# A change to a kernel

A Trainium2 kernel in raw Bass. Each change is traced through the code before it is run; then its result is given, and at the end why.

## The inputs

From the reference program:

~~~python
kernel_name = 'mk_early_fusion_embed_d1_tok_img512_r4_d51876'
~~~

The reference program's inputs, by name, type and shape:

~~~text
x: float32 [64, 96, 96, 3]
x_txt: int32 [64, 32]
L0_tok_conv_w: float32 [16, 16, 15, 128]
L0_tok_conv_b: float32 [128]
L0_tok_gamma: float32 [128]
L0_tok_beta: float32 [128]
L0_tok_dense_w: float32 [128, 128]
L0_tok_dense_b: float32 [128]
L0_txt_bin_embeddings: float32 [51, 128]
L0_txt_w1: float32 [1, 128]
L0_txt_b1: float32 [128]
L0_txt_w2: float32 [128, 128]
L0_txt_b2: float32 [128]
L0_attn_expand: float32 [128, 544]
L0_attn_project: float32 [256, 128]
L0_attn_position_bias_mult: float32 []
L0_ffn_gamma: float32 [128]
L0_ffn_beta: float32 [128]
L0_ffn_Wd: float32 [64, 128, 128]
L0_ffn_spline_bases: float32 [64, 128, 16]
L0_ffn_spline_slopes: float32 [64, 128, 16]
L0_ffn_Wu: float32 [64, 128, 128]
L0_ffn_scale: float32 [64]
~~~

## The kernel

This version passes the check below. Parts that the changes do not touch are left out, as marked.

~~~python
from contextlib import ExitStack
import numpy as np
import concourse.bass as bass
from concourse import mybir
F32 = mybir.dt.float32
BF16 = mybir.dt.bfloat16
I32 = mybir.dt.int32
ALU = mybir.AluOpType
ACT = mybir.ActivationFunctionType
AX = mybir.AxisListType
P = 128
D = 128
B = 64
IMG = 96
PATCH = 16
CH = 3
GRID_W = IMG // PATCH
S_IMG = GRID_W * GRID_W
S_TXT = 32
S = S_IMG + S_TXT
N = B * S
GB = 4
NG = B // GB
GI = GB * S_IMG
HI = GI // 2
GT = GB * S_TXT
GS = GB * S
WIN = PATCH + 2
KCH = 8
KP = (WIN * WIN - 4) * CH // KCH
BINS = 51
NB = BINS - 1
QK = 16
KOFF = 32
E = 64
CL = 8
TPC = E // CL
GRID = 16
T = N // P
TT = 2 * P
NT2 = N // TT
ST = 32
NTILE = -(-(E + (N - E) // ST) // 8) * 8
TI = 8
SI = TI * ST
NI = NTILE // TI
SLOTS = NTILE * ST
WROW = 2 * D + 2 * GRID
SIG_C = E // NG
EPS_TOK = 1e-3
EPS = 1e-5
HUGE = 3.0e38
RING = 4
WR = 4
ROW = 2 * D + 2
TOK, SCL = 2 * D, 2 * D + 1
def fixed(g):
    return isinstance(g, int)
def pipelined(eng, n, stages, unroll=2):
    stages = sorted(stages, key=lambda at: -at[0])
    depth = stages[0][0]
    head = -(-(depth + unroll) // unroll) * unroll
    rest = (n - head) // unroll * unroll + head
    def peeled(i):
        for lag, stage in stages:
            if 0 <= i - lag < n:
                stage(i - lag, (i - lag) % unroll)
    for i in range(head):
        peeled(i)
    with eng.Fori(head // unroll, rest // unroll) as turn:
        for u in range(unroll):
            for lag, stage in stages:
                stage(turn * unroll + (u - lag), (u - lag) % unroll)
    for i in range(rest, n + depth):
        peeled(i)
def free_again(eng, sem, g, slots):
    if not fixed(g) or g >= slots:
        eng.wait_ge(sem, g - slots + 1)
def spread_to(ap, dim, count):
    ap = ap.unsqueeze(dim)
    return ap.broadcast_to([count if i == dim else n for i, n in enumerate(ap.shape)])
def build(nc, t, out):
    with ExitStack() as ctx:
        def sb(name, shape, dt=F32):
            return ctx.enter_context(nc.sbuf_tensor(name, shape, dt))
        def sem(name):
            return ctx.enter_context(nc.semaphore(name))
        bank = [ctx.enter_context(nc.psum_tensor(f"bank{i}", [P, 512], F32)) for i in range(8)]
        slots = nc.dram_tensor("slots", (SLOTS, ROW), F32).ap()
        ident = sb("ident", [P, P])
        centre = sb("centre", [P, P])
        c128 = sb("c128", [P, 2])
        before = sb("before", [P, P], BF16)
        upto = sb("upto", [E, E], BF16)
        ones_bf = sb("ones_bf", [P, P], BF16)
        tie = sb("tie", [P, E])
        tile_no = sb("tile_no", [E, NTILE])
        rel = sb("rel", [S, S])
        causal = sb("causal", [S, S])
# ... lines 100 to 106 left out
        bins = sb("bins", [BINS, D])
        x_col = sb("x_col", [GT, NG], I32)
        is0 = sb("is0", [GT, NG])
        not0 = sb("not0", [GT, NG])
# ... lines 111 to 120 left out
        h2T = sb("h2T", [P, N])
        x_txt = h2T[:, 0:B * S_TXT].bitcast(I32)
        ctr1 = h2T
        ctr2 = nxT
# ... lines 125 to 132 left out
        LOOK = 2 * GRID // 2 * SI
# ... lines 134 to 145 left out
        keys = sb("keys", [P, 2, 2 * E])
        best = sb("best", [P, 2, 2])
        small = sb("small", [P, 2, 8])
        sig_sum = sb("sig_sum", [P, E])
        sig_tile = sb("sig_tile", [P, E])
        sig_clsum = sb("sig_clsum", [P, CL])
        sig_cl = sb("sig_cl", [P, CL])
        w_tile = sb("w_tile", [P, E], BF16)
        w_cl = sb("w_cl", [P, E], BF16)
        cnt = sb("cnt", [P, E], BF16)
        tot_i = sb("tot_i", [E, 2], I32)
        ntile = sb("ntile", [E, 2], BF16)
        ends = sb("ends", [E, 1])
        started = sb("started", [E, NTILE], BF16)
        owner = sb("owner", [P, NTILE], I32)
        base = sb("base", [P, E])
        slot_f = sb("slot_f", [P, T])
        slot_i = sb("slot_i", [P, T], I32)
        token_no = sb("token_no", [P, T], I32)
        scaled = sb("scaled", [P, 2, 2 * E])
        wts = sb("wts", [P, WR, TI, WROW])
        rows_in = sb("rows_in", [P, WR, 2, ROW])
        blank = rows_in[:, :, :, :].rearrange("p r a c -> p (r a) c")
        rows_out = sb("rows_out", [P, 2, 2, D])
        bits = h2T[:, 0:4 * SI].bitcast(I32).rearrange("p (b n) -> p b n", n=SI)
        plus1 = h2T[:, 4 * SI:5 * SI]
        cell_at = h2T[:, 5 * SI:6 * SI]
        below = h2T[:, 6 * SI:7 * SI]
        inside = h2T[:, 7 * SI:8 * SI]
        s_ld = {k: sem(f"ld_{k}") for k in ("const", "text", "image", "attn", "route")}
        s_patch = [sem(f"patch{i}") for i in range(RING)]
        names = """conv_used fold_done fold_step setup_step mask_ready
            hid_ready enc_mm enc_ready sim_mm top_ready exp_ready prob_step prob_ready pt_mm pt_ready
            emb_mm emb_ready txt_cols
            conv_mm conv_ready ctr_mm ctr_ready var_mm root_ready recip_ready spread_mm norm_ready
            dense_mm img_ready bias_mm bias_ready
            ctr1_mm ctr1_ready var1_mm root1_ready recip1_ready spread1_mm x1_ready nx1_ready hx_ready
            pre_mm gate_ready
            qk_mm q_ready k_ready lin_mm loc_ready vT_ready vt_mm v_ready s_mm soft_step sum_step shifted_ready
            expd_ready p_ready pp_mm pp_ready av_mm at_ready out_mm h2_ready
            ctr2_mm ctr2_ready var2_mm root2_ready recip2_ready spread2_mm x2_ready res_ready xf_ready sign_ready
            turn_mm xf_out res_out score_mm key_step choice_ready
            sig_used sig_red sig_step sig_ready
            cnt_ready scan_ready place_step route_mm route_dve owner_ready slots_ready zero_set zero_filled scattered scale_step
            turn3_mm x3_ready h3_mm cell_ready fill_ready wait_carried look_step spline_ready y_mm y_ready
            row_ready row_waited scale_ready numbered blank_set""".split()
        s = {name: sem(name) for name in names}
        s_sig = [sem(f"sig{i}") for i in range(WR)]
        s_rows = [sem(f"rows{i}") for i in range(WR)]
        s_wts = [sem(f"wts{i}") for i in range(WR)]
        s_stored = [sem(f"stored{i}") for i in range(WR)]
        COLS = dict(w1=0, b1=1, b2=2, conv_b=3, tok_gamma=4, tok_beta=5, dense_b=6, ffn_gamma=7, ffn_beta=8)
        def col(name):
            return cols[:, COLS[name]:COLS[name] + 1]
        def cols_of(g, width):
            return bass.ds(g * width, width)
        sig_buf = wts[:, :, 0:SIG_C, 0:D]
        block = ctx.enter_context(nc.Block())
        @block.sync
        def _(sp):
            sp.dma_start(x_txt[:, :], t["x_row"].partition_broadcast(P)).then_inc(s_ld["text"], 16)
            for name, dst in (("cols", cols), ("w2", w2), ("bins_t", bins_t), ("x_col", x_col), ("bins", bins)):
                sp.dma_start(dst[:, :], t[name]).then_inc(s_ld["text"], 16)
            sp.dma_start(ident[:, :], t["ident"]).then_inc(s_ld["const"], 16)
            sp.dma_start(centre[:, :], t["centre"]).then_inc(s_ld["const"], 16)
            sp.dma_start(c128[:, :], t["c128"]).then_inc(s_ld["const"], 16)
            sp.dma_start(eps[:, :], t["eps"]).then_inc(s_ld["const"], 16)
            sp.dma_start(w5, t["w5"]).then_inc(s_ld["image"], 16)
            sp.dma_start(dense[:, :], t["dense"]).then_inc(s_ld["image"], 16)
            def load_sig(c):
                if c >= WR:
                    sp.wait_ge(s["sig_red"], c - WR + 1)
                sp.dma_start(sig_buf[:, c % WR],
                             t["packs"][c * SIG_C:(c + 1) * SIG_C, :, 0:D].rearrange("e p h -> p e h")
                             ).then_inc(s_sig[c % WR], 16)
            for c in range(WR):
                load_sig(c)
            for g in range(NG):
                if g == RING:
                    for c in range(WR, NG):
                        load_sig(c)
                if g >= RING:
                    sp.wait_ge(s["conv_mm"], g - RING + 1)
                sp.dma_start(patches[:, g % RING], t["patches"][g]).then_inc(s_patch[g % RING], 16)
            sp.wait_ge(s["owner_ready"], 1)
            sp.wait_ge(s["sig_red"], NG)
            def load_packs(g, par):
                free_again(sp, s["y_mm"], g, WR)
                for j in range(TI):
                    e = sp.value_load(owner[0:1, bass.ds(g * TI + j, 1)], min_val=0, max_val=E - 1)
                    sp.dma_start(wts[:, par, j, :], t["packs"][bass.ds(e, 1)].rearrange("e p w -> (e p) w")
                                 ).then_inc(s_wts[par], 16)
            def load_rows(g, par):
                if fixed(g) and g == 0:
                    sp.wait_ge(s["scattered"], 16 * T)
                if not fixed(g) or g >= WR:
                    sp.wait_ge(s_stored[par], (g - par) * (32 // WR))
                sp.dma_start(rows_in[:, par],
                             slots[bass.ds(g * SI, SI), :].rearrange("(a p) c -> p a c", p=P)
                             ).then_inc(s_rows[par], 16)
            pipelined(sp, NI, [(0, load_packs), (1, load_rows)], unroll=WR)
            for k in range(WR):
                sp.wait_ge(s_stored[k], 32 * len(range(k, NI, WR)))
        @block.gpsimd
        def _(pool):
            for name, dst in (("before", before), ("upto", upto), ("ones_bf", ones_bf), ("tie", tie),
                              ("tile_no", tile_no), ("token_no", token_no)):
                pool.dma_start(dst[:, :], t[name]).then_inc(s_ld["route"], 16)
            pool.dma_start(scale_row[:, :], t["scale"].partition_broadcast(P)).then_inc(s_ld["route"], 16)
            pool.wait_ge(s_ld["image"], 32)
            for k in range(1, 5):
                if k > 1:
                    pool.wait_ge(s["fold_step"], k - 1)
                pool.tensor_tensor(w5[:, 0, :], w5[:, 0, :], w5[:, k, :], ALU.add
                                   ).then_inc(s["fold_step"] if k < 4 else s["fold_done"], 1)
            def add_norm(g, par):
                pool.wait_ge(s["x1_ready"], g + 1)
                here = hT[:, cols_of(g, TT)]
                pool.tensor_tensor(here, here, s_d[:, par, 0:TT], ALU.add).then_inc(s["hx_ready"], 1)
            pipelined(pool, NT2, [(3, add_norm)])
            pool.memset(blank, 0.0).then_inc(s["zero_set"], 1)
            pool.wait_ge(s["zero_set"], 1)
            pool.memset(blank[:, :, TOK:TOK + 1].bitcast(I32), N).then_inc(s["blank_set"], 1)
            pool.wait_ge(s["blank_set"], 1)
            some = P * 2 * WR
            for c in range(0, SLOTS, some):
                n = min(some, SLOTS - c)
                pool.dma_start(slots[c:c + n, :].rearrange("(p a) c -> p a c", p=P),
                               blank[:, 0:n // P, :]).then_inc(s["zero_filled"], 16)
            n_zero = -(-SLOTS // some)
            def add_res(g, par):
                pool.wait_ge(s["x2_ready"], g + 1)
                free_again(pool, s["turn_mm"], g, 2)
                pool.tensor_tensor(s_e[:, par, 0:TT], h2T[:, cols_of(g, TT)], s_d[:, par, 0:TT],
                                   ALU.add).then_inc(s["res_ready"], 1)
            pipelined(pool, NT2, [(4, add_res)])
            pool.wait_ge(s["zero_filled"], 16 * n_zero)
            pool.wait_ge(s["slots_ready"], 1)
            pool.wait_ge(s["res_out"], NT2)
            pool.wait_ge(s["scale_ready"], NT2)
            pool.wait_ge(s["numbered"], 1)
            for i in range(T):
                pool.indirect_dma_start(slots[:, :], bass.IndirectOffsetOnAxis(ap=slot_i[:, i:i + 1], axis=0),
                                        rows[:, i, :], None).then_inc(s["scattered"], 16)
            def store(g, par):
                pool.wait_ge(s["y_ready"], 2 * g + 2)
                here = rows_out[:, par % 2]
                pool.tensor_tensor(here, here, rows_in[:, par, :, D:2 * D], ALU.add).then_inc(s["row_ready"], 1)
                pool.wait_ge(s["row_ready"], g + 1)
                pool.sem_inc(s["row_waited"], 1)
                for a in range(2):
                    pool.indirect_dma_start(
                        out[:, :], bass.IndirectOffsetOnAxis(ap=rows_in[:, par, a, TOK:TOK + 1].bitcast(I32), axis=0),
                        here[:, a, :], None, bounds_check=N - 1, oob_is_err=False).then_inc(s_stored[par], 16)
            pipelined(pool, NI, [(2, store)], unroll=WR)
        @block.scalar
        def _(act):
            for name, dst in (("rel", rel), ("causal", causal), ("veil", veil), ("expand", expand)):
                act.dma_start(dst[:, :], t[name]).then_inc(s_ld["attn"], 16)
            act.dma_start(project[:, :, :], t["project"]).then_inc(s_ld["attn"], 16)
            act.dma_start(pbm[:, :], t["pbm"].partition_broadcast(P)).then_inc(s_ld["attn"], 16)
            act.wait_ge(s_ld["text"], 16 * 6)
            def hidden(g, par):
                free_again(act, s["enc_mm"], g, 2)
                act.activation(s_a[:, par, 0:GT], x_txt[:, cols_of(g, GT)], ACT.Relu, bias=col("b1"),
                               scale=col("w1")).then_inc(s["hid_ready"], 1)
            def encoded(g, par):
                act.wait_ge(s["enc_mm"], g + 1)
                free_again(act, s["sim_mm"], g, 2)
                act.activation(s_b[:, par, 0:GT], bank[0][:, 0:GT], ACT.Identity, bias=col("b2")
                               ).then_inc(s["enc_ready"], 1)
            def exps(g, par):
                act.wait_ge(s["top_ready"], g + 1)
                free_again(act, s["prob_ready"], g, 2)
                act.activation(s_c[:, par, 0:NB], bank[4 + par][:, 0:NB], ACT.Exp, bias=small[:, par, 0:1],
                               accum_out=small[:, par, 1:2]).then_inc(s["exp_ready"], 1)
            def embedded(g, par):
                act.wait_ge(s["emb_mm"], g + 1)
                act.activation(hT[:, cols_of(g, GS)].rearrange("p (b s) -> p b s", s=S)[:, :, S_IMG:S],
                               bank[3][:, 0:GT].rearrange("p (b s) -> p b s", s=S_TXT), ACT.Copy
                               ).then_inc(s["emb_ready"], 1)
            pipelined(act, NG, [(0, hidden), (1, encoded), (3, exps), (5, embedded)])
            def conv_out(g, par):
                act.wait_ge(s["conv_mm"], g + 1)
                free_again(act, s["ctr_mm"], g, 2)
                act.activation(s_a[:, par, 0:GI], bank[0][:, 0:GI], ACT.Identity, bias=col("conv_b")
                               ).then_inc(s["conv_ready"], 1)
            def centred(g, par):
                act.wait_ge(s["ctr_mm"], g + 1)
                free_again(act, s["norm_ready"], g, 2)
                act.activation(s_b[:, par, 0:GI], bank[1][:, 0:GI], ACT.Copy).then_inc(s["ctr_ready"], 1)
                act.activation(s_c[:, par, 0:GI], bank[1][:, 0:GI], ACT.Square).then_inc(s["ctr_ready"], 1)
            def root(g, par):
                act.wait_ge(s["var_mm"], g + 1)
                free_again(act, s["recip_ready"], g, 2)
                act.activation(roots[0:HI, par, 0:2], bank[2][0:HI, 0:2], ACT.Sqrt, bias=eps[0:HI, 0:1]
                               ).then_inc(s["root_ready"], 1)
            def image_out(g, par):
                act.wait_ge(s["dense_mm"], g + 1)
                act.activation(hT[:, cols_of(g, GS)].rearrange("p (b s) -> p b s", s=S)[:, :, 0:S_IMG],
                               bank[4][:, 0:GI].rearrange("p (b s) -> p b s", s=S_IMG), ACT.Identity,
                               bias=dense_bias[:, 0:1]).then_inc(s["img_ready"], 1)
# ... lines 348 to 350 left out
            act.wait_ge(s_ld["const"], 16 * 4)
            pipelined(act, NG, [(0, conv_out), (1, centred), (2, root), (4, image_out)])
            def centred1(g, par):
                act.wait_ge(s["ctr1_mm"], g + 1)
                act.activation(ctr1[:, cols_of(g, TT)], bank[0][:, 0:TT], ACT.Copy).then_inc(s["ctr1_ready"], 1)
                free_again(act, s["var1_mm"], g, 2)
                act.activation(s_c[:, par, 0:TT], bank[0][:, 0:TT], ACT.Square).then_inc(s["ctr1_ready"], 1)
            def root1(g, par):
                act.wait_ge(s["var1_mm"], g + 1)
                free_again(act, s["recip1_ready"], g, 2)
                v = bank[1][:, 0:2]
                act.activation(roots[:, par, 0:2], v, ACT.Sqrt, bias=eps[:, 1:2]).then_inc(s["root1_ready"], 1)
                act.activation(roots[:, par, 2:4], v, ACT.Sqrt, bias=eps[:, 2:3], scale=1.0 + EPS
                               ).then_inc(s["root1_ready"], 1)
            pipelined(act, NT2, [(0, centred1), (1, root1)])
            def gates(g, par):
                act.wait_ge(s["pre_mm"], g + 1)
                act.activation(gate_loc[:, cols_of(g, GS)], bank[4 + par][:, 0:GS], ACT.Gelu
                               ).then_inc(s["gate_ready"], 1)
                act.activation(gate_v[:, cols_of(g, GS)], bank[6 + par][:, 0:GS], ACT.Gelu
                               ).then_inc(s["gate_ready"], 1)
            pipelined(act, NG, [(0, gates)])
            def q_out(g, par):
                act.wait_ge(s["qk_mm"], g + 1)
                free_again(act, s["s_mm"], g, 2)
                act.activation(s_a[0:QK, par], bank[0][0:QK, 0:GS], ACT.Copy).then_inc(s["q_ready"], 1)
            def v_out(g, par):
                act.wait_ge(s["vt_mm"], g + 1)
                free_again(act, s["av_mm"], g, 2)
                act.activation(s_v[0:S, par], bank[3][0:S, :], ACT.Copy).then_inc(s["v_ready"], 1)
            def soft_exp(g, par):
                act.wait_ge(s["shifted_ready"], g + 1)
                act.activation(s_d[0:S, par], s_d[0:S, par], ACT.Exp).then_inc(s["expd_ready"], 1)
            def p_out(g, par):
                act.wait_ge(s["pp_mm"], g + 1)
                free_again(act, s["av_mm"], g, 2)
                act.activation(s_c[0:S, par], bank[5][0:S, 0:GS], ACT.Copy).then_inc(s["pp_ready"], 1)
            def attended(g, par):
                act.wait_ge(s["av_mm"], g + 1)
                free_again(act, s["out_mm"], g, 2)
                act.activation(s_e[:, par], bank[6][:, 0:GS], ACT.Copy).then_inc(s["at_ready"], 1)
            pipelined(act, NG, [(0, q_out), (2, soft_exp), (3, v_out), (4, p_out), (5, attended)])
            def centred2(g, par):
                act.wait_ge(s["ctr2_mm"], g + 1)
                act.activation(ctr2[:, cols_of(g, TT)], bank[0][:, 0:TT], ACT.Copy).then_inc(s["ctr2_ready"], 1)
                free_again(act, s["var2_mm"], g, 2)
                act.activation(s_c[:, par, 0:TT], bank[0][:, 0:TT], ACT.Square).then_inc(s["ctr2_ready"], 1)
            def root2(g, par):
                act.wait_ge(s["var2_mm"], g + 1)
                free_again(act, s["recip2_ready"], g, 2)
                v = bank[1][:, 0:2]
                act.activation(roots[:, par, 0:2], v, ACT.Sqrt, bias=eps[:, 1:2]).then_inc(s["root2_ready"], 1)
                act.activation(roots[:, par, 2:4], v, ACT.Sqrt, bias=eps[:, 2:3], scale=1.0 + EPS
                               ).then_inc(s["root2_ready"], 1)
            def affine(g, par):
                act.wait_ge(s["x2_ready"], g + 1)
                free_again(act, s["turn_mm"], g, 2)
                act.activation(s_c2[:, par], s_xn[:, par], ACT.Identity, bias=col("ffn_beta"),
                               scale=col("ffn_gamma")).then_inc(s["xf_ready"], 1)
                act.wait_ge(s["xf_ready"], g + 1)
                act.activation(signs[:, par], s_c2[:, par], ACT.Sign).then_inc(s["sign_ready"], 1)
            def turned(g, par):
                act.wait_ge(s["turn_mm"], g + 1)
                pair = rows[:, bass.ds(g * 2, 2), :]
                act.activation(pair[:, :, 0:D], bank[4][:, 0:TT].rearrange("p (i d) -> p i d", d=D), ACT.Copy
                               ).then_inc(s["xf_out"], 1)
                act.activation(pair[:, :, D:2 * D], bank[5][:, 0:TT].rearrange("p (i d) -> p i d", d=D), ACT.Copy
                               ).then_inc(s["res_out"], 1)
            s_xn = s_v[:, :, 0:TT]
            s_c2 = s_a[:, :, 0:TT]
            pipelined(act, NT2, [(0, centred2), (1, root2), (4, affine), (6, turned)])
            def x_out(g, par):
                act.wait_ge(s["turn3_mm"], g + 1)
                free_again(act, s["h3_mm"], g, 2)
                act.activation(s_a[:, par % 2, 0:SI], bank[0][:, 0:SI], ACT.Copy).then_inc(s["x3_ready"], 1)
            def cell(g, par):
                act.wait_ge(s["h3_mm"], g + 1)
                free_again(act, s["spline_ready"], g, 2)
                act.activation(s_b[:, par % 2, 0:SI], bank[1][:, 0:SI], ACT.Sigmoid).then_inc(s["cell_ready"], 1)
            def fill(g, par):
                for a in range(2):
                    tab = wts[:, par, :, 2 * D + a * GRID:2 * D + (a + 1) * GRID:2]
                    act.activation(look[:, par % 2, a].rearrange("p k (j n) -> p k j n", n=ST),
                                   spread_to(tab.rearrange("p j k -> p k j"), 3, ST),
                                   ACT.Copy).then_inc(s["fill_ready"], 1)
            def y_out(g, par):
                act.wait_ge(s["y_mm"], g + 1)
                if not fixed(g) or g >= 2:
                    before_last = (par - 2) % WR
                    act.wait_ge(s_stored[before_last], (g - 2 - before_last) * (32 // WR) + 32)
                for a in range(2):
                    act.activation(rows_out[:, par % 2, a], bank[2][:, a * D:(a + 1) * D], ACT.Copy,
                                   scale=rows_in[:, par, a, SCL:SCL + 1]).then_inc(s["y_ready"], 1)
            pipelined(act, NI, [(0, x_out), (0, cell), (0, fill), (2, y_out)], unroll=WR)
        @block.tensor
        def _(pe):
            def mm(o, l, r, start=True, stop=True):
                return pe.matmul(o, l, r, start=start, stop=stop)
            pe.wait_ge(s_ld["text"], 16 * 6)
            pe.wait_ge(s_ld["const"], 16 * 4)
            def encode(g, par):
                pe.wait_ge(s["hid_ready"], g + 1)
                free_again(pe, s["enc_ready"], g, 1)
                mm(bank[0][:, 0:GT], w2[:, :], s_a[:, par, 0:GT]).then_inc(s["enc_mm"], 1)
            def similar(g, par):
                pe.wait_ge(s["enc_ready"], g + 1)
                free_again(pe, s["exp_ready"], g, 2)
                mm(bank[4 + par][:, 0:NB], s_b[:, par, 0:GT], bins_t[:, :]).then_inc(s["sim_mm"], 1)
            def turn_p(g, par):
                pe.wait_ge(s["prob_ready"], g + 1)
                free_again(pe, s["pt_ready"], g, 1)
                pe.transpose(bank[2][:, 0:GT], s_d[:, par, 0:P], ident[:, :]).then_inc(s["pt_mm"], 1)
            def embed(g, par):
                pe.wait_ge(s["pt_ready"], g + 1)
                free_again(pe, s["emb_ready"], g, 1)
                mm(bank[3][:, 0:GT], bins[:, :], s_e[0:BINS, par, 0:GT]).then_inc(s["emb_mm"], 1)
            pipelined(pe, NG, [(0, encode), (2, similar), (4, turn_p), (5, embed)])
            pe.wait_ge(s_ld["image"], 32)
            pe.wait_ge(s["emb_ready"], NG)
# ... lines 470 to 472 left out
            def conv(g, par):
                r = par % RING
                pe.wait_ge(s_patch[r], (g - par) * (16 // RING) + 16)
                free_again(pe, s["conv_ready"], g, 1)
                for k in range(KCH):
                    last = mm(bank[0][:, 0:GI], folded[:, k, :], patches[:, r, k, :], k == 0, k == KCH - 1)
                last.then_inc(s["conv_mm"], 1)
            def centre_y(g, par):
                pe.wait_ge(s["conv_ready"], g + 1)
                if not fixed(g) or g >= 1:
                    pe.wait_ge(s["ctr_ready"], 2 * g)
                mm(bank[1][:, 0:GI], centre[:, :], s_a[:, par % 2, 0:GI]).then_inc(s["ctr_mm"], 1)
            def variance(g, par):
                pe.wait_ge(s["ctr_ready"], 2 * g + 2)
                free_again(pe, s["root_ready"], g, 1)
                for j in range(2):
                    last = mm(bank[2][0:HI, j:j + 1], s_c[:, par % 2, j * HI:(j + 1) * HI], c128[:, 0:1])
                last.then_inc(s["var_mm"], 1)
            def spread(g, par):
                pe.wait_ge(s["recip_ready"], g + 1)
                free_again(pe, s["norm_ready"], g, 1)
                for j in range(2):
                    last = mm(bank[3][:, j * HI:(j + 1) * HI],
                              recips[0:HI, par % 2, j:j + 1].broadcast_to([HI, P]), ident[0:HI, 0:HI])
                last.then_inc(s["spread_mm"], 1)
            def dense_mm(g, par):
                pe.wait_ge(s["norm_ready"], g + 1)
                free_again(pe, s["img_ready"], g, 1)
                mm(bank[4][:, 0:GI], dense[:, :], s_d[:, par % 2, 0:GI]).then_inc(s["dense_mm"], 1)
            pipelined(pe, NG, [(0, conv), (1, centre_y), (2, variance), (3, spread), (4, dense_mm)], unroll=RING)
            pe.wait_ge(s["img_ready"], NG)
            def centre_h(g, par):
                if not fixed(g) or g >= 1:
                    pe.wait_ge(s["ctr1_ready"], 2 * g)
                mm(bank[0][:, 0:TT], centre[:, :], hT[:, cols_of(g, TT)]).then_inc(s["ctr1_mm"], 1)
            def variance1(g, par):
                pe.wait_ge(s["ctr1_ready"], 2 * g + 2)
                if not fixed(g) or g >= 1:
                    pe.wait_ge(s["root1_ready"], 2 * g)
                for j in range(2):
                    last = mm(bank[1][:, j:j + 1], s_c[:, par, j * P:(j + 1) * P], c128[:, 0:1])
                last.then_inc(s["var1_mm"], 1)
# ... lines 515 to 525 left out
            def gate_mm(g, par):
                if not fixed(g) or g >= 2:
                    pe.wait_ge(s["gate_ready"], 2 * g - 2)
                mm(bank[4 + par][:, 0:GS], expand[:, 2 * P:3 * P], nxT[:, cols_of(g, GS)])
                mm(bank[6 + par][:, 0:GS], expand[:, 3 * P:4 * P], nxT[:, cols_of(g, GS)]
                   ).then_inc(s["pre_mm"], 1)
# ... lines 532 to 555 left out
            def turn_probs(g, par):
                pe.wait_ge(s["p_ready"], g + 1)
                free_again(pe, s["pp_ready"], g, 1)
                for j in range(GB):
                    at = slice(j * S, (j + 1) * S)
                    last = pe.transpose(bank[5][0:S, at], s_g[0:S, par, at], ident[0:S, 0:S])
                last.then_inc(s["pp_mm"], 1)
# ... lines 563 to 570 left out
            def project_mm(g, par):
                pe.wait_ge(s["at_ready"], g + 1)
                free_again(pe, s["h2_ready"], g, 1)
                mm(bank[7][:, 0:GS], project[:, 0, :], gate_loc[:, cols_of(g, GS)], True, False)
                mm(bank[7][:, 0:GS], project[:, 1, :], s_e[:, par], False, True).then_inc(s["out_mm"], 1)
            pipelined(pe, NG, [(0, qk_lin), (2, values_scores), (4, turn_probs), (5, attend), (6, project_mm)])
            pe.wait_ge(s["h2_ready"], NG)
            pe.wait_ge(s["sig_ready"], 1)
            def centre_2(g, par):
                if not fixed(g) or g >= 1:
                    pe.wait_ge(s["ctr2_ready"], 2 * g)
                mm(bank[0][:, 0:TT], centre[:, :], h2T[:, cols_of(g, TT)]).then_inc(s["ctr2_mm"], 1)
            def variance2(g, par):
                pe.wait_ge(s["ctr2_ready"], 2 * g + 2)
                if not fixed(g) or g >= 1:
                    pe.wait_ge(s["root2_ready"], 2 * g)
                for j in range(2):
                    last = mm(bank[1][:, j:j + 1], s_c[:, par, j * P:(j + 1) * P], c128[:, 0:1])
                last.then_inc(s["var2_mm"], 1)
# ... lines 590 to 597 left out
            def turn_score(g, par):
# ... lines 599 to 601 left out
                free_again(pe, s["res_out"], g, 1)
                if not fixed(g) or g >= 1:
                    pe.wait_ge(s["key_step"], 2 * g - 1)
                for j in range(2):
                    at = slice(j * P, (j + 1) * P)
                    mm(bank[6][:, j * E:(j + 1) * E], signs[:, par, at], w_cl[:, :], True, False)
                    mm(bank[6][:, j * E:(j + 1) * E], signs[:, par, at], w_tile[:, :], False, True
                       ).then_inc(s["score_mm"], 1)
                for j in range(2):
                    at = slice(j * P, (j + 1) * P)
                    pe.transpose(bank[4][:, at], s_a[:, par, at], ident[:, :])
                    last = pe.transpose(bank[5][:, at], s_e[:, par, at], ident[:, :])
                last.then_inc(s["turn_mm"], 1)
            pipelined(pe, NT2, [(0, centre_2), (1, variance2), (3, spread2), (5, turn_score)])
            pe.wait_ge(s["cnt_ready"], 1)
            pe.wait_ge(s_ld["route"], 16 * 7)
            mm(bank[0][0:E, 0:1], cnt[:, :], ones_bf[:, 0:1]).then_inc(s["route_mm"], 1)
            pe.wait_ge(s["route_dve"], 3)
            mm(bank[1][:, 0:E], ntile[:, 1:2].broadcast_to([E, P]), before[0:E, 0:E], True, False)
            mm(bank[1][:, 0:E], before[:, :], cnt[:, :], False, True)
            mm(bank[2][0:E, 0:1], upto[:, :], ntile[:, 0:1]).then_inc(s["route_mm"], 1)
            pe.wait_ge(s["route_dve"], 5)
            mm(bank[3][:, 0:NTILE], ones_bf[0:E, :], started[:, :]).then_inc(s["route_mm"], 1)
            pe.wait_ge(s["res_out"], NT2)
            def turn_rows(g, par):
                pe.wait_ge(s_rows[par], (g - par) * (16 // WR) + 16)
                free_again(pe, s["x3_ready"], g, 1)
                for a in range(2):
                    last = pe.transpose(bank[0][:, a * P:(a + 1) * P], rows_in[:, par, a, 0:D], ident[:, :])
                last.then_inc(s["turn3_mm"], 1)
            def down(g, par):
                pe.wait_ge(s_wts[par], (g - par) * (16 * TI // WR) + 16 * TI)
                pe.wait_ge(s["x3_ready"], g + 1)
                free_again(pe, s["cell_ready"], g, 1)
                for j in range(TI):
                    at = slice(j * ST, (j + 1) * ST)
                    last = mm(bank[1][:, at], wts[:, par, j, 0:D], s_a[:, par % 2, at])
                last.then_inc(s["h3_mm"], 1)
            def up(g, par):
                pe.wait_ge(s["spline_ready"], g + 1)
                if not fixed(g) or g >= 1:
                    pe.wait_ge(s["y_ready"], 2 * g)
                for j in range(TI):
                    a, q = j // 4, j % 4
                    last = mm(bank[2][q * ST:(q + 1) * ST, a * D:(a + 1) * D],
                              s_c[:, par % 2, j * ST:(j + 1) * ST], wts[:, par, j, D:2 * D])
                last.then_inc(s["y_mm"], 1)
            pipelined(pe, NI, [(0, turn_rows), (0, down), (2, up)], unroll=WR)
        @block.vector
        def _(dve):
            dve.wait_ge(s_ld["text"], 16 * 6)
            dve.tensor_scalar(is0[:, :], x_col[:, :], 0.0, None, ALU.is_equal).then_inc(s["setup_step"], 1)
            dve.tensor_scalar(not0[:, :], x_col[:, :], 0.0, None, ALU.not_equal).then_inc(s["setup_step"], 1)
            dve.wait_ge(s["setup_step"], 2)
            dve.memset(s_d[:, :, BINS:P], 0.0).then_inc(s["setup_step"], 1)
            dve.wait_ge(s["setup_step"], 3)
            def top(g, par):
                dve.wait_ge(s["sim_mm"], g + 1)
                dve.tensor_reduce(small[:, par, 0:1], bank[4 + par][:, 0:NB], AX.X, ALU.max, negate=True
                                  ).then_inc(s["top_ready"], 1)
            def probs(g, par):
                dve.wait_ge(s["exp_ready"], g + 1)
                free_again(dve, s["pt_mm"], g, 2)
# ... lines 665 to 670 left out
            def p_out(g, par):
                dve.wait_ge(s["pt_mm"], g + 1)
                free_again(dve, s["emb_mm"], g, 2)
                dve.tensor_copy(s_e[0:BINS, par, 0:GT], bank[2][0:BINS, 0:GT]).then_inc(s["pt_ready"], 1)
            def sum_wd(g, par):
                dve.wait_ge(s_sig[par], (g - par) * (16 // WR) + 16)
                dve.tensor_reduce(sig_sum[:, bass.ds(g * SIG_C, SIG_C)], sig_buf[:, par], AX.X, ALU.add
                                  ).then_inc(s["sig_red"], 1)
            pipelined(dve, NG, [(2, lambda g, par: top(g, par % 2)), (3, lambda g, par: probs(g, par % 2)),
                                (4, lambda g, par: p_out(g, par % 2)), (4, sum_wd)], unroll=WR)
            dve.wait_ge(s["sig_red"], NG)
            def sign_of(dst, src, scratch):
                n = sign_of.n
                dve.tensor_scalar(scratch, src, 0.0, None, ALU.is_lt).then_inc(s["sig_step"], 1)
                dve.tensor_scalar(dst, src, 0.0, None, ALU.is_gt).then_inc(s["sig_step"], 1)
                dve.wait_ge(s["sig_step"], n + 2)
                dve.tensor_tensor(dst, dst, scratch, ALU.subtract).then_inc(s["sig_step"], 1)
                dve.wait_ge(s["sig_step"], n + 3)
                sign_of.n = n + 4
# ... lines 690 to 695 left out
            sign_of(sig_cl[:, :], sig_clsum[:, :], scr[:, 0:CL])
            dve.tensor_scalar(w_tile[:, :], sig_tile[:, :], float(TPC), None, ALU.mult).then_inc(s["sig_step"], 1)
            dve.tensor_scalar(w_cl[:, :].rearrange("p (c j) -> p c j", j=TPC),
                              spread_to(sig_cl[:, :], 2, TPC), CL * 4096.0, None, ALU.mult
                              ).then_inc(s["sig_ready"], 1)
            dve.wait_ge(s["sig_ready"], 1)
# ... lines 702 to 708 left out
            def recip(g, par):
                dve.wait_ge(s["root_ready"], g + 1)
                free_again(dve, s["spread_mm"], g, 2)
                dve.reciprocal(recips[0:HI, par, 0:2], roots[0:HI, par, 0:2]).then_inc(s["recip_ready"], 1)
            def norm(g, par):
                dve.wait_ge(s["spread_mm"], g + 1)
                dve.wait_ge(s["ctr_ready"], 2 * g + 2)
                free_again(dve, s["dense_mm"], g, 2)
                dve.scalar_tensor_tensor(out=s_d[:, par, 0:GI], in0=s_b[:, par, 0:GI], scalar=col("tok_gamma"),
                                         in1=bank[3][:, 0:GI], op0=ALU.mult, op1=ALU.mult
                                         ).then_inc(s["norm_ready"], 1)
            pipelined(dve, NG, [(2, recip), (3, norm)])
            def recip1(g, par):
                dve.wait_ge(s["root1_ready"], 2 * g + 2)
                free_again(dve, s["spread1_mm"], g, 2)
                dve.reciprocal(recips[:, par, 0:4], roots[:, par, 0:4]).then_inc(s["recip1_ready"], 1)
# ... lines 725 to 767 left out
            def add_out(g, par):
                dve.wait_ge(s["out_mm"], g + 1)
                dve.tensor_tensor(h2T[:, cols_of(g, GS)], hT[:, cols_of(g, GS)], bank[7][:, 0:GS], ALU.add
                                  ).then_inc(s["h2_ready"], 1)
            pipelined(dve, NG, [(0, kv), (2, shifted), (3, normalised), (6, add_out)])
            def recip2(g, par):
                dve.wait_ge(s["root2_ready"], 2 * g + 2)
                free_again(dve, s["spread2_mm"], g, 2)
                dve.reciprocal(recips[:, par, 0:4], roots[:, par, 0:4]).then_inc(s["recip2_ready"], 1)
# ... lines 777 to 784 left out
            def choose(g, par):
# ... lines 786 to 796 left out
                dve.tensor_tensor(mine, onehot[:, :, bass.ds(g * 2, 2)].rearrange("p e i -> p i e"),
                                  spread_to(scale_row[:, :], 1, 2), ALU.mult).then_inc(s["scale_step"], 1)
                dve.wait_ge(s["scale_step"], g + 1)
                dve.tensor_reduce(rows[:, bass.ds(g * 2, 2), SCL], mine, AX.X, ALU.add).then_inc(s["scale_ready"], 1)
            dve.wait_ge(s_ld["route"], 16 * 7)
            dve.tensor_copy(rows[:, :, TOK].bitcast(I32), token_no[:, :]).then_inc(s["numbered"], 1)
            pipelined(dve, NT2, [(1, recip2), (3, norm2), (6, choose)])
            dve.wait_ge(s["choice_ready"], NT2)
            with nc.allow_low_precision("counts up to T are exact in bfloat16"):
                dve.tensor_reduce(cnt[:, :], onehot, AX.X, ALU.add).then_inc(s["cnt_ready"], 1)
            flat = hT[:, 0:E * T]
            dve.tensor_tensor_scan(upto_here, flat, flat, 0.0, ALU.add, ALU.max).then_inc(s["scan_ready"], 1)
            dve.wait_ge(s["route_mm"], 1)
            dve.tensor_scalar(tot_i[:, 0:1], bank[0][0:E, 0:1], float(ST - 1), None, ALU.add
                              ).then_inc(s["route_dve"], 1)
            dve.wait_ge(s["route_dve"], 1)
            dve.tensor_scalar(tot_i[:, 1:2], tot_i[:, 0:1], ST.bit_length() - 1, None, ALU.arith_shift_right
                              ).then_inc(s["route_dve"], 1)
            dve.wait_ge(s["route_dve"], 2)
            dve.tensor_copy(ntile[:, 0:1], tot_i[:, 1:2])
            dve.tensor_scalar(ntile[:, 1:2], tot_i[:, 1:2], float(ST), None, ALU.mult).then_inc(s["route_dve"], 1)
            dve.wait_ge(s["route_mm"], 2)
            dve.tensor_copy(ends[:, :], bank[2][0:E, 0:1]).then_inc(s["route_dve"], 1)
            dve.wait_ge(s["route_dve"], 4)
            dve.tensor_scalar(started[:, :], tile_no[:, :], ends[:, 0:1], None, ALU.is_ge
                              ).then_inc(s["route_dve"], 1)
            dve.wait_ge(s["scan_ready"], 1)
            ends_here = upto_here.rearrange("p (e i) -> p e i", i=T)[:, 0:E - 1, T - 1]
            dve.tensor_copy(base[:, 0:1], bank[1][:, 0:1]).then_inc(s["place_step"], 1)
            dve.tensor_tensor(base[:, 1:E], bank[1][:, 1:E], ends_here, ALU.subtract).then_inc(s["place_step"], 1)
            dve.wait_ge(s["place_step"], 2)
            def by_expert(ap):
                return ap.rearrange("p (e i) -> p e i", i=T)
            dve.tensor_tensor(by_expert(place_of), by_expert(upto_here), spread_to(base[:, :], 2, T), ALU.add
                              ).then_inc(s["place_step"], 1)
            dve.wait_ge(s["place_step"], 3)
            dve.tensor_tensor(weighed, place_of, flat, ALU.mult).then_inc(s["place_step"], 1)
            dve.wait_ge(s["place_step"], 4)
            dve.tensor_reduce(slot_f[:, :], by_expert(weighed).rearrange("p e i -> p i e"), AX.X, ALU.add
                              ).then_inc(s["place_step"], 1)
            dve.wait_ge(s["place_step"], 5)
            dve.tensor_scalar(slot_i[:, :], slot_f[:, :], -1.0, None, ALU.add).then_inc(s["slots_ready"], 1)
            dve.wait_ge(s["route_mm"], 3)
            dve.tensor_scalar(owner[:, :], bank[3][:, 0:NTILE], float(E - 1), None, ALU.min
                              ).then_inc(s["owner_ready"], 1)
            LEVELS = GRID.bit_length() - 1
            def predicated_after(count):
                dve.wait_ge(s["look_step"], count)
                dve.sem_inc(s["wait_carried"], 1)
            low = 23 - LEVELS
            steps = LEVELS + 4
            def spline(g, par):
                dve.wait_ge(s["fill_ready"], 2 * g + 2)
                dve.wait_ge(s["cell_ready"], g + 1)
# ... lines 851 to 853 left out
                for b in range(LEVELS):
                    dve.tensor_scalar(bits[:, b, :], plus1.bitcast(I32), 1 << (low + b), None, ALU.bitwise_and)
                dve.tensor_scalar(cell_at.bitcast(I32), plus1.bitcast(I32), -(1 << low), None, ALU.bitwise_and
                                  ).then_inc(s["look_step"], 1)
                dve.wait_ge(s["look_step"], steps * g + 2)
                dve.scalar_tensor_tensor(out=below, in0=cell_at, scalar=1.0, in1=x, op0=ALU.subtract,
                                         op1=ALU.subtract).then_inc(s["look_step"], 1)
                for a in range(2):
                    tab = wts[:, par, :, 2 * D + a * GRID + 1:2 * D + (a + 1) * GRID:2]
                    last = dve.copy_predicated(
                        table[:, a].rearrange("p k (j n) -> p k j n", n=ST),
                        spread_to(bits[:, 0, :].rearrange("p (j n) -> p j n", n=ST), 1, GRID // 2),
                        spread_to(tab.rearrange("p j k -> p k j"), 3, ST))
                last.then_inc(s["look_step"], 1)
                for b in range(1, LEVELS):
                    predicated_after(steps * g + 3 + b)
                    step = 1 << b
                    both = table.rearrange("p a k n -> p (a k) n")
                    lo, hi = both[:, 0::step, :], both[:, step // 2::step, :]
                    dve.copy_predicated(lo, spread_to(bits[:, b, :], 1, lo.shape[1]), hi
                                        ).then_inc(s["look_step"], 1)
                dve.wait_ge(s["look_step"], steps * g + 3 + LEVELS)
                dve.scalar_tensor_tensor(out=inside, in0=table[:, 1, 0], scalar=-float(GRID), in1=below,
                                         op0=ALU.mult, op1=ALU.mult).then_inc(s["look_step"], 1)
                dve.wait_ge(s["look_step"], steps * g + 4 + LEVELS)
                free_again(dve, s["y_mm"], g, 2)
                dve.tensor_tensor(s_c[:, half, 0:SI], table[:, 0, 0], inside, ALU.add
                                  ).then_inc(s["spline_ready"], 1)
            pipelined(dve, NI, [(1, spline)], unroll=WR)
def _layout(x, x_txt, L0_tok_conv_w, L0_tok_conv_b, L0_tok_gamma, L0_tok_beta, L0_tok_dense_w, L0_tok_dense_b,
            L0_txt_bin_embeddings, L0_txt_w1, L0_txt_b1, L0_txt_w2, L0_txt_b2, L0_attn_expand, L0_attn_project,
            L0_attn_position_bias_mult, L0_ffn_gamma, L0_ffn_beta, L0_ffn_Wd, L0_ffn_spline_bases,
            L0_ffn_spline_slopes, L0_ffn_Wu, L0_ffn_scale):
    a = np.asarray
    keep = [i * WIN + j for i in range(WIN) for j in range(WIN)
            if not (i in (0, WIN - 1) and j in (0, WIN - 1))]
    px = np.pad(a(x), ((0, 0), (1, 1), (1, 1), (0, 0)))
    rows = [px[:, i:i + IMG:PATCH, j:j + IMG:PATCH, :][:, 0:GRID_W, 0:GRID_W] for i in range(WIN) for j in range(WIN)]
    win = np.stack([rows[k] for k in keep])
    win = win.transpose(0, 4, 1, 2, 3).reshape(KCH, KP, NG, GI)
    patches = np.ascontiguousarray(win.transpose(2, 1, 0, 3))
    w = a(L0_tok_conv_w)
    w5 = np.zeros((5, WIN, WIN, CH, D), np.float32)
    for k, (di, dj) in enumerate(((0, 0), (0, -1), (0, 1), (-1, 0), (1, 0))):
        w5[k, 1 + di:1 + di + PATCH, 1 + dj:1 + dj + PATCH] = w[:, :, k * CH:(k + 1) * CH, :]
    w5 = w5.reshape(5, WIN * WIN, CH, D)[:, keep].reshape(5, KCH, KP, D)
    w5 = np.ascontiguousarray(w5.transpose(2, 0, 1, 3)).reshape(KP, 5, KCH * D)
    bins = a(L0_txt_bin_embeddings)
    vectors = (a(L0_txt_w1)[0], L0_txt_b1, L0_txt_b2, L0_tok_conv_b, L0_tok_gamma, L0_tok_beta, L0_tok_dense_b,
               L0_ffn_gamma, L0_ffn_beta)
    ex = a(L0_attn_expand)
    qk = np.zeros((D, 64), np.float32)
    qk[:, 0:QK] = ex[:, 0:QK]
    qk[:, KOFF:KOFF + QK] = ex[:, QK:2 * QK]
    expand = np.concatenate([ex[:, 2 * QK:], qk], axis=1)
    packs = np.concatenate([a(L0_ffn_Wd).transpose(0, 2, 1), a(L0_ffn_Wu).transpose(0, 2, 1),
                            a(L0_ffn_spline_bases), a(L0_ffn_spline_slopes)], axis=2)
    at = np.arange(S)
    e = np.arange(E)
    bf = mybir.dt.np(BF16)
    return dict(
        patches=patches, w5=w5, w2=a(L0_txt_w2), bins=bins, bins_t=bins[1:].T, cols=np.stack([a(v) for v in vectors], 1),
        x_row=a(x_txt).reshape(B * S_TXT), x_col=a(x_txt).reshape(NG, GT).T, dense=a(L0_tok_dense_w),
        expand=expand, project=a(L0_attn_project).reshape(2, P, D).transpose(1, 0, 2),
        pbm=a(L0_attn_position_bias_mult).reshape(1), scale=a(L0_ffn_scale), packs=packs,
        ident=np.eye(P, dtype=np.float32),
        centre=(np.eye(P) - 1.0 / P).astype(np.float32),
        c128=np.tile(np.array([1.0 / P, 1.0], np.float32), (P, 1)),
        eps=np.tile(np.array([EPS_TOK, EPS, EPS * EPS], np.float32), (P, 1)),
        rel=(at[None, :] - at[:, None]).astype(np.float32),
        causal=(at[None, :] <= at[:, None]).astype(np.float32),
        veil=np.where(at[None, :] <= at[:, None], 0.0, -HUGE).astype(np.float32),
        before=np.triu(np.ones((P, P)), 1).astype(bf), upto=np.triu(np.ones((E, E))).astype(bf),
        ones_bf=np.ones((P, P)).astype(bf),
        tie=np.tile(((CL - 1 - e // TPC) * 4096 + (TPC - 1 - e % TPC)).astype(np.float32), (P, 1)),
        token_no=np.arange(N, dtype=np.int32).reshape(T, P).T,
        tile_no=np.tile(np.arange(NTILE, dtype=np.float32), (E, 1)),
    )
def kernel(**inputs):
# ... lines 933 to 936 left out
    t = {k[3:]: nc.dram_tensor(k, v.shape, mybir.dt.from_np(v.dtype), kind="ExternalInput").ap()
         for k, v in arrays.items()}
    out = nc.dram_tensor("out", (N, D), F32, kind="ExternalOutput").ap()
    build(nc, t, out)
    r = run_bass_kernel_spmd(nc, [arrays], core_ids=[0])
    return r.results[0]["out"].reshape(B, S, D)
~~~

## The check

Each version is built for the chip and then run in the instruction-level simulator with its race detector on. The run must end, and the outputs must be finite and agree with the reference within bounds. A version can fail by a data race, a semaphore race, a deadlock, NaN or inf, wrong values, a read of memory that it has not written, or a refusal by the build. The simulator fills memory that was never written with NaN and refuses most reads of bytes that still belong to an earlier tile.

## Change 1, to the kernel above

~~~diff
--- before.py
+++ after.py
@@ -44,6 +44,7 @@
 TI = 8
 SI = TI * ST
 NI = NTILE // TI
+NI_SURE = -(-(N // ST) // TI)
 SLOTS = NTILE * ST
 WROW = 2 * D + 2 * GRID
 SIG_C = E // NG
@@ -56,11 +57,11 @@
 TOK, SCL = 2 * D, 2 * D + 1
 def fixed(g):
     return isinstance(g, int)
-def pipelined(eng, n, stages, unroll=2):
+def pipelined(eng, n, stages, unroll=2, sure=None):
     stages = sorted(stages, key=lambda at: -at[0])
     depth = stages[0][0]
     head = -(-(depth + unroll) // unroll) * unroll
-    rest = (n - head) // unroll * unroll + head
+    rest = ((sure or n) - head) // unroll * unroll + head
     def peeled(i):
         for lag, stage in stages:
             if 0 <= i - lag < n:
@@ -76,6 +77,14 @@
 def free_again(eng, sem, g, slots):
     if not fixed(g) or g >= slots:
         eng.wait_ge(sem, g - slots + 1)
+def where_used(eng, tiles, stage):
+    def run(g, par):
+        if not fixed(g) or g < NI_SURE:
+            stage(g, par)
+        else:
+            with eng.If(tiles > g * TI):
+                stage(g, par)
+    return run
 def spread_to(ap, dim, count):
     ap = ap.unsqueeze(dim)
     return ap.broadcast_to([count if i == dim else n for i, n in enumerate(ap.shape)])
@@ -158,6 +167,7 @@
         ends = sb("ends", [E, 1])
         started = sb("started", [E, NTILE], BF16)
         owner = sb("owner", [P, NTILE], I32)
+        used = sb("used", [P, 1], I32)
         base = sb("base", [P, E])
         slot_f = sb("slot_f", [P, T])
         slot_i = sb("slot_i", [P, T], I32)
@@ -186,7 +196,7 @@
             ctr2_mm ctr2_ready var2_mm root2_ready recip2_ready spread2_mm x2_ready res_ready xf_ready sign_ready
             turn_mm xf_out res_out score_mm key_step choice_ready
             sig_used sig_red sig_step sig_ready
-            cnt_ready scan_ready place_step route_mm route_dve owner_ready slots_ready zero_set zero_filled scattered scale_step
+            cnt_ready scan_ready place_step route_mm route_dve used_ready owner_ready slots_ready zero_set zero_filled scattered scale_step
             turn3_mm x3_ready h3_mm cell_ready fill_ready wait_carried look_step spline_ready y_mm y_ready
             row_ready row_waited scale_ready numbered blank_set""".split()
         s = {name: sem(name) for name in names}
@@ -243,9 +253,14 @@
                 sp.dma_start(rows_in[:, par],
                              slots[bass.ds(g * SI, SI), :].rearrange("(a p) c -> p a c", p=P)
                              ).then_inc(s_rows[par], 16)
-            pipelined(sp, NI, [(0, load_packs), (1, load_rows)], unroll=WR)
-            for k in range(WR):
-                sp.wait_ge(s_stored[k], 32 * len(range(k, NI, WR)))
+            sp.wait_ge(s["used_ready"], 1)
+            tiles = sp.value_load(used[0:1, 0:1], min_val=NI_SURE * TI - TI + 1, max_val=NTILE)
+            pipelined(sp, NI, [(0, where_used(sp, tiles, load_packs)), (1, where_used(sp, tiles, load_rows))],
+                      unroll=WR, sure=NI_SURE)
+            def stored(g, par):
+                sp.wait_ge(s_stored[par], 32 * (g // WR + 1))
+            for g in range(NI_SURE - WR, NI):
+                where_used(sp, tiles, stored)(g, g % WR)
         @block.gpsimd
         def _(pool):
             for name, dst in (("before", before), ("upto", upto), ("ones_bf", ones_bf), ("tie", tie),
@@ -297,7 +312,9 @@
                     pool.indirect_dma_start(
                         out[:, :], bass.IndirectOffsetOnAxis(ap=rows_in[:, par, a, TOK:TOK + 1].bitcast(I32), axis=0),
                         here[:, a, :], None, bounds_check=N - 1, oob_is_err=False).then_inc(s_stored[par], 16)
-            pipelined(pool, NI, [(2, store)], unroll=WR)
+            pool.wait_ge(s["used_ready"], 1)
+            tiles = pool.value_load(used[0:1, 0:1], min_val=NI_SURE * TI - TI + 1, max_val=NTILE)
+            pipelined(pool, NI, [(2, where_used(pool, tiles, store))], unroll=WR, sure=NI_SURE)
         @block.scalar
         def _(act):
             for name, dst in (("rel", rel), ("causal", causal), ("veil", veil), ("expand", expand)):
@@ -441,7 +458,10 @@
                 for a in range(2):
                     act.activation(rows_out[:, par % 2, a], bank[2][:, a * D:(a + 1) * D], ACT.Copy,
                                    scale=rows_in[:, par, a, SCL:SCL + 1]).then_inc(s["y_ready"], 1)
-            pipelined(act, NI, [(0, x_out), (0, cell), (0, fill), (2, y_out)], unroll=WR)
+            act.wait_ge(s["used_ready"], 1)
+            tiles = act.value_load(used[0:1, 0:1], min_val=NI_SURE * TI - TI + 1, max_val=NTILE)
+            pipelined(act, NI, [(lag, where_used(act, tiles, stage)) for lag, stage in
+                                ((0, x_out), (0, cell), (0, fill), (2, y_out))], unroll=WR, sure=NI_SURE)
         @block.tensor
         def _(pe):
             def mm(o, l, r, start=True, stop=True):
@@ -619,6 +639,7 @@
             pe.wait_ge(s["route_dve"], 3)
             mm(bank[1][:, 0:E], ntile[:, 1:2].broadcast_to([E, P]), before[0:E, 0:E], True, False)
             mm(bank[1][:, 0:E], before[:, :], cnt[:, :], False, True)
+            mm(bank[4][:, 0:1], ones_bf[0:E, :], ntile[:, 0:1])
             mm(bank[2][0:E, 0:1], upto[:, :], ntile[:, 0:1]).then_inc(s["route_mm"], 1)
             pe.wait_ge(s["route_dve"], 5)
             mm(bank[3][:, 0:NTILE], ones_bf[0:E, :], started[:, :]).then_inc(s["route_mm"], 1)
@@ -646,7 +667,10 @@
                     last = mm(bank[2][q * ST:(q + 1) * ST, a * D:(a + 1) * D],
                               s_c[:, par % 2, j * ST:(j + 1) * ST], wts[:, par, j, D:2 * D])
                 last.then_inc(s["y_mm"], 1)
-            pipelined(pe, NI, [(0, turn_rows), (0, down), (2, up)], unroll=WR)
+            pe.wait_ge(s["used_ready"], 1)
+            tiles = pe.value_load(used[0:1, 0:1], min_val=NI_SURE * TI - TI + 1, max_val=NTILE)
+            pipelined(pe, NI, [(lag, where_used(pe, tiles, stage)) for lag, stage in
+                               ((0, turn_rows), (0, down), (2, up))], unroll=WR, sure=NI_SURE)
         @block.vector
         def _(dve):
             dve.wait_ge(s_ld["text"], 16 * 6)
@@ -820,6 +844,7 @@
             dve.wait_ge(s["route_dve"], 4)
             dve.tensor_scalar(started[:, :], tile_no[:, :], ends[:, 0:1], None, ALU.is_ge
                               ).then_inc(s["route_dve"], 1)
+            dve.tensor_copy(used[:, :], bank[4][:, 0:1]).then_inc(s["used_ready"], 1)
             dve.wait_ge(s["scan_ready"], 1)
             ends_here = upto_here.rearrange("p (e i) -> p e i", i=T)[:, 0:E - 1, T - 1]
             dve.tensor_copy(base[:, 0:1], bank[1][:, 0:1]).then_inc(s["place_step"], 1)
@@ -879,7 +904,9 @@
                 free_again(dve, s["y_mm"], g, 2)
                 dve.tensor_tensor(s_c[:, half, 0:SI], table[:, 0, 0], inside, ALU.add
                                   ).then_inc(s["spline_ready"], 1)
-            pipelined(dve, NI, [(1, spline)], unroll=WR)
+            dve.wait_ge(s["used_ready"], 1)
+            tiles = dve.value_load(used[0:1, 0:1], min_val=NI_SURE * TI - TI + 1, max_val=NTILE)
+            pipelined(dve, NI, [(1, where_used(dve, tiles, spline))], unroll=WR, sure=NI_SURE)
 def _layout(x, x_txt, L0_tok_conv_w, L0_tok_conv_b, L0_tok_gamma, L0_tok_beta, L0_tok_dense_w, L0_tok_dense_b,
             L0_txt_bin_embeddings, L0_txt_w1, L0_txt_b1, L0_txt_w2, L0_txt_b2, L0_attn_expand, L0_attn_project,
             L0_attn_position_bias_mult, L0_ffn_gamma, L0_ffn_beta, L0_ffn_Wd, L0_ffn_spline_bases,
~~~

### Trace

1. The hunks in order.
   - `NI_SURE` is added.
   - `pipelined` gains `sure`, which shortens the rolled loop.
   - `where_used` wraps a stage in `eng.If(tiles > g * TI)`.
   - SBUF `used` [P,1] I32 is added, and the semaphore `used_ready`.
   - SP: wait, `value_load`, wrapped loads, and a new tail of waits on `s_stored`.
   - Pool: wait, load, wrapped `store`.
   - ACT: the same for `x_out`, `cell`, `fill`, `y_out`.
   - PE: a new matmul into `bank[4][:, 0:1]` between the bank 1 and bank 2 routing matmuls; wrapped `turn_rows`, `down`, `up`.
   - DVE: `tensor_copy(used, bank[4][:, 0:1])` with `used_ready`; wrapped `spline`.

2. Constants. N = 64·68 = 4352 and T = 34, so NT2 = 17. NTILE = 64 + 4288//32 = 198, rounded up to 200. NI = 25, and N//ST = 136 gives NI_SURE = 17. The sum of ceil(count/32) is at least 136 and at most 198. The value_load bounds are 129 and 200, so they hold. Group 16 needs tiles > 128, which is always true, so skipping its test is sound.

3. `pipelined` with sure = 17. With depth 2 and unroll 4, head = 8 and rest = (17-8)//4·4+8 = 16. The Fori covers turns 2 and 3, i = 8..15, with g at most 15. Steps i = 16..26 are peeled with integer g, so the guard sees `fixed(g)`. Depth 1 also gives head 8 and rest 16. With sure None, the old formula returns. This hunk keeps every stage index once.

4. Could engines disagree on which groups run? All read the same `used[0:1, 0:1]`, after `wait_ge(s["used_ready"], 1)`. The condition is monotone in g: if group g runs, all earlier ones do. For g = 20 in `load_packs`, the wait is y_mm >= 17, from groups 0..16. `y_out` at 20 waits for s_stored[2] >= (20-2-2)·8+32 = 160, which is groups 2, 6, 10, 14, 18, all executed if 20 is. No wait asks for a skipped group.

5. The SP tail. `stored` runs for g = 13..24. At 13 it waits for s_stored[1] >= 128, from groups 1, 5, 9, 13. At 16 it waits for s_stored[0] >= 160, from 0, 4, 8, 12, 16. Could group 17's completions fill a wait meant for 13? `load_rows(17)` waits for s_stored[1] >= (17-1)·8 = 128 first, so 17's store follows it. With tiles = 136 the last waits are 13, 14, 15, 16, one for each parity. All output is awaited.

6. Data in a partly used group. Unused slots hold the zero fill and token N, and `bounds_check=N - 1` drops them. `owner` is clipped to E-1. Nothing in a skipped group feeds a used one, and the values stay right.

7. The new matmul's operands. `ones_bf[0:E, :]` is [64,128] and `ntile[:, 0:1]` is [64,1], both bf16 on partitions 0..63. The output is [128,1] fp32. ntile is at most 136 per expert, exact in bf16, and the sum is fp32. `ntile` is written before the route_dve increment to 3 in the same DVE queue. The second ntile write carries the increment, and the bank 2 matmul reads column 0 under that same wait. Column 0's copy precedes it on the FIFO. Bank 1's group is closed before the matmul, and the new one has its own start in bank 4, so no accumulation state is mixed.

8. The DVE read of bank 4. The copy follows `dve.wait_ge(s["route_mm"], 2)`. That increment sits on the bank 2 matmul, issued after the bank 4 one. The Trainium skill, on TensorE, states that MATMULs complete in program order, so the data is there. The fp32 count converts to I32 exactly. PSUM is legal for VectorE to read, and `used` is in SBUF.

9. Who had bank 4 before this matmul? `turn_score` writes it: `pe.transpose(bank[4][:, at], s_a[:, par, at], ident[:, :])`. ACT reads it in `turned`: `act.wait_ge(s["turn_mm"], g + 1)`, then `act.activation(pair[:, :, 0:D], bank[4][:, 0:TT]..., ACT.Copy).then_inc(s["xf_out"], 1)`. For g = 16, the last, that read starts once turn_mm reaches 17.
   Is it finished before PE's write? PE's waits after the last `turn_score` are cnt_ready >= 1, s_ld route >= 112, route_dve >= 3. Only after all three routing steps comes `pe.wait_ge(s["res_out"], NT2)`, which would cover it. Inside `turn_score(16)`, res_out >= 16 covers groups 0..15 only.

10. Could the DVE chain order it indirectly? cnt_ready follows `dve.wait_ge(s["choice_ready"], NT2)`. Choices come from the scores in bank 6, whose score_mm increments PE issues before the transposes. The chain then goes route_mm 1, from bank 0, and route_dve 1, 2, 3. None of these printed waits is on xf_out or res_out, nor on an ACT increment that comes after the last `turned`. Eleven lines of `choose` and the head of `turn_score` are left out. The latter runs before the last transposes, so it cannot cover group 16. On the printed lines, `choose` needs nothing from `turned`: it writes only column SCL of `rows`, and ACT writes columns 0..2D.

11. The old routing matmuls used banks 0 to 3. Bank 0 was last read by `centred2` and bank 1 by `root2`. Those reads feed norm2 and the scores, hence cnt_ready. Bank 4 has no such link. ACT's read of [128, 256] of bank 4 and PE's write of column 0 are unordered: a write after read on the same bytes. The Trainium skill also makes a TensorE write and a ScalarE read of the same bank and quadrant a collision if they overlap. In time, the DVE routing chain probably lets ACT finish, but nothing guarantees it.

12. `used` itself: written once and read after used_ready on every engine, DVE included. DVE's own wait precedes its load. `used` adds 4 data bytes per partition, too little to change space.

13. Weighing. The guards, counts and tail waits close. The one open place is bank 4: PE's new matmul against ACT's last copy out of `turn_mm`'s result, with the res_out wait placed after it. A race detector that follows semaphores should report it, even if the values would come out right. What remains uncertain is an unseen wait in `choose`. The forecast is a data race.

Verdict before the run: it fails with a data race (chance of passing: 15 in 100).

### Result

The version failed with a data race.

~~~text
PsumBankConflict: PSUM bank conflict (core 0): PE WRITE(bank4) and the earlier Activation READ(bank4) both use PSUM bank 4, partitions 0-31, and nothing orders them: the earlier instruction is Activation instruction #466 and engine PE is only synchronized with Activation instructions through #465.
Prior Instruction I-4205 : ACT Activation wait:S[turn_mm]>=17 out=[dt.float32@gates_all_set+8256:[[8772, 128], [258, 2], [1, 128]]] in=[dt.float32@bank4_set:[[512, 128], [1, 256]], 0, 1, 0] func=ActivationFunctionType.Copy  update:S[xf_out]++1
Current Instruction I-6015 :  PE Matmult out=[dt.float32@bank4_set:[[512, 128], [1, 1]]] in=[dt.bfloat16@ntile_set:[[2, 64], [1, 1]], dt.bfloat16@ones_bf_set:[[128, 64], [1, 128]]] start_tensor_calc=True stop_tensor_calc=True tile_size=(64, 128) tile_position=(0, 0) 
~~~

## Trying a fix

Steps 9 to 11 found it: Activation #466 is `turned`'s bank 4 read at `turn_mm` 17, while PE, synchronized only through #465, issues I-6015 into bank 4. The existing `res_out` wait must precede that matmul; moving it suffices.

~~~diff
--- before.py
+++ after.py
@@ -640,9 +640,9 @@
             mm(bank[1][:, 0:E], ntile[:, 1:2].broadcast_to([E, P]), before[0:E, 0:E], True, False)
             mm(bank[1][:, 0:E], before[:, :], cnt[:, :], False, True)
+            pe.wait_ge(s["res_out"], NT2)
             mm(bank[4][:, 0:1], ones_bf[0:E, :], ntile[:, 0:1])
             mm(bank[2][0:E, 0:1], upto[:, :], ntile[:, 0:1]).then_inc(s["route_mm"], 1)
             pe.wait_ge(s["route_dve"], 5)
             mm(bank[3][:, 0:NTILE], ones_bf[0:E, :], started[:, :]).then_inc(s["route_mm"], 1)
-            pe.wait_ge(s["res_out"], NT2)
             def turn_rows(g, par):
                 pe.wait_ge(s_rows[par], (g - par) * (16 // WR) + 16)
~~~

The 17th `res_out` increment follows the last `xf_out` copy on ACT, so the wait covers both reads. No cycle arises: `turned(16)` needs only `turn_mm` 17, which PE has already issued. Later PE work still follows the moved wait, and the bank and space totals stay the same. The remaining risk is a fault in the conditional groups or the register loads, which the first error stopped before reaching. Chance of passing: 85 in 100.

The patched version passed the check.

The run confirms that waiting for `res_out` at `NT2` before the bank 4 matmul orders it after the last `turned` read, and that the guarded groups pass with these inputs; the patched version was not run on a chip. The patch cures the fault and keeps the whole change. It gives up the overlap of the matmuls after the wait with ACT's last bank 5 copy; on the printed order, `xf_out` at `NT2` would ask less.

## Why change 1 failed

The deciding rule is in the Trainium skill's page on PSUM: a TensorE write and a ScalarE read of one bank and quadrant need an order between them. Before the change, the printed routing matmuls stayed in banks 0 to 3, and no printed line wrote bank 4 after the last transposes, so the late `res_out` wait was enough.

That page says the chip does not arbitrate: an overlap raises `PSUM_COLLISION` and can corrupt the read. A run on a chip could thus go wrong if the two overlap, or if the write to column 0 lands before the read. The DVE chain in between may keep them apart, but it does not order them (not run).

The trace in hindsight. Steps 9 to 11 decided it, and their finding holds: before the new matmul, the printed waits reach `res_out` only at 16.

Step 10 left eleven lines of `choose` open. The message settles that doubt, since it reports no order between PE and the last bank 4 read. Step 11 argues banks 0 and 1 through `norm2`, whose body is not printed, but printed waits bear it out: `variance2(16)` waits for `ctr2_ready` at 34, and `recip2(16)` waits for `root2_ready` at 34 before DVE gives `cnt_ready`. The patched version keeps the guards, the tail waits and the `used` load, and its pass supports steps 3 to 8 in the simulator.

To carry over. When a matmul is added in a PSUM bank that an earlier phase used, find the last access to that bank, in the same quadrants, by each other engine, and check that PE's waits put the matmul after it, directly or through another engine's increments. A slot-reuse wait inside the loop stops at least one trip short: one with a single slot, as here, and more with more slots.
